# Spreading each place's auxiliary units around the probability-times-context step on three engines, with an earlier start for the setup transposes

A Trainium2 kernel in raw Bass, reviewed for correctness before it was run.

## The reference

~~~python
import numpy as np
import jax
import jax.numpy as jnp
def _softmax(x, axis=-1):
    return jax.nn.softmax(x, axis=axis)
def _gelu(x):
    return jax.nn.gelu(x, approximate=True)
def _silu(x):
    return jax.nn.silu(x)
def _sigmoid(x):
    return jax.nn.sigmoid(x)
def _layernorm(x, axis=-1, eps=1e-05):
    m = jnp.mean(x, axis=axis, keepdims=True)
    v = jnp.var(x, axis=axis, keepdims=True)
    return (x - m) / jnp.sqrt(v + eps)
def _scatter_add(tgt, idx, src, axis=0):
    return tgt.at[idx].add(src)
def _segment_sum(src, seg, n):
    return jax.ops.segment_sum(src, seg, n)
kernel_name = 'mk_flamingo_gated_d1_seqx_r8_492b33'
def setup_inputs(seed: int=0):
    np.random.seed(seed)
    _w = jnp.asarray
    def _rec_inputs():
        import jax
        import jax.numpy as jnp
        _rk = jax.random.key(seed)
        x = 7.22e-05 + 1 * jax.random.normal(jax.random.fold_in(_rk, 1), (16, 100, 128), jnp.float32)
        _lenS = 100 - jax.random.randint(jax.random.fold_in(_rk, 7), (16,), 0, max(1, 100 // 4) + 1, jnp.int32)
        _lenS2 = 1444 - jax.random.randint(jax.random.fold_in(_rk, 8), (16,), 0, max(1, 1444 // 4) + 1, jnp.int32)
        _ctx_768P = jax.random.normal(jax.random.fold_in(_rk, 11), (16, 16, 96), jnp.float32)
        _ctx_768c = jax.random.dirichlet(jax.random.fold_in(_rk, 511), 0.3 * jnp.ones((16,), jnp.float32), (16, 1444))
        _ctx_768t = jnp.einsum('bsk,bkd->bsd', _ctx_768c, _ctx_768P)
        _ctx_768t = _ctx_768t * jax.lax.rsqrt(jnp.mean(jnp.square(_ctx_768t)) + 1e-12) * 0.953939
        ctx_768 = -0.000191848 + 0.999787 * (_ctx_768t + 0.3 * jax.random.normal(jax.random.fold_in(_rk, 611), (16, 1444, 96), jnp.float32))
        _g = jax.random.normal(jax.random.fold_in(_rk, 9001), (2, 1), jnp.float32)
        _g = jnp.sign(_g) * jnp.maximum(jnp.abs(_g), 1.0) + (_g == 0) * 1.0
        g_xattn = _g[0]
        g_ffn = _g[1]
        return (x, ctx_768, g_xattn, g_ffn)
    x, ctx_768, g_xattn, g_ffn = _rec_inputs()
    def _L0_xattn_setup():
        import jax, jax.numpy as jnp
        import numpy as np
        HEADS = 16
        DIM_HEAD = 64
        QUERY_DIM = 128
        CONTEXT_DIM = 96
        INNER = HEADS * DIM_HEAD
        SCALE = DIM_HEAD ** (-0.5)
        key = jax.random.key(seed)
        ks = jax.random.split(key, 7)
        B, Sq, Skv = (4, 256, 256)
        x = jax.random.normal(ks[0], (B, Sq, QUERY_DIM), dtype=jnp.float32)
        context = jax.random.normal(ks[1], (B, Skv, CONTEXT_DIM), dtype=jnp.float32)
        w_q = jax.random.normal(ks[2], (QUERY_DIM, INNER), dtype=jnp.float32) / np.sqrt(QUERY_DIM)
        w_k = jax.random.normal(ks[3], (CONTEXT_DIM, INNER), dtype=jnp.float32) / np.sqrt(CONTEXT_DIM)
        w_v = jax.random.normal(ks[4], (CONTEXT_DIM, INNER), dtype=jnp.float32) / np.sqrt(CONTEXT_DIM)
        w_o = jax.random.normal(ks[5], (INNER, QUERY_DIM), dtype=jnp.float32) / np.sqrt(INNER)
        b_o = jax.random.normal(ks[6], (QUERY_DIM,), dtype=jnp.float32) * 0.02
        return {'x': x, 'context': context, 'w_q': w_q, 'w_k': w_k, 'w_v': w_v, 'w_o': w_o, 'b_o': b_o}
    _L0_xattn_all = _L0_xattn_setup()
    _L0_xattn_in = {k: v for k, v in _L0_xattn_all.items() if k in ('w_q', 'w_k', 'w_v', 'w_o', 'b_o')}
    del _L0_xattn_all
    def _L0_ffn_setup():
        import jax, jax.numpy as jnp
        import numpy as np
        D_MODEL = 128
        N_HEADS = 16
        D_HEAD = D_MODEL // N_HEADS
        N_EXPERTS = 8
        TOP_K = 2
        D_FF = 256
        EPS = 1e-06
        def rmsnorm(x, w):
            return x * jax.lax.rsqrt(jnp.mean(x * x, axis=-1, keepdims=True) + EPS) * w
        def swiglu(x, w_gate, w_up, w_down):
            return jax.nn.silu(x @ w_gate) * (x @ w_up) @ w_down
        key = jax.random.key(seed)
        ks = jax.random.split(key, 16)
        s = 0.02
        B, S = (2, 256)
        return {'X': jax.random.normal(ks[0], (B, S, D_MODEL), dtype=jnp.float32), 'norm1_w': jnp.ones((D_MODEL,), jnp.float32), 'norm2_w': jnp.ones((D_MODEL,), jnp.float32), 'wq': jax.random.normal(ks[1], (D_MODEL, D_MODEL), jnp.float32) * s, 'wk': jax.random.normal(ks[2], (D_MODEL, D_MODEL), jnp.float32) * s, 'wv': jax.random.normal(ks[3], (D_MODEL, D_MODEL), jnp.float32) * s, 'wo': jax.random.normal(ks[4], (D_MODEL, D_MODEL), jnp.float32) * s, 'router_w': jax.random.normal(ks[5], (D_MODEL, N_EXPERTS), jnp.float32) * s, 'sh_gate': jax.random.normal(ks[6], (D_MODEL, D_FF), jnp.float32) * s, 'sh_up': jax.random.normal(ks[7], (D_MODEL, D_FF), jnp.float32) * s, 'sh_down': jax.random.normal(ks[8], (D_FF, D_MODEL), jnp.float32) * s, 'e_gate': jax.random.normal(ks[9], (N_EXPERTS, D_MODEL, D_FF), jnp.float32) * s, 'e_up': jax.random.normal(ks[10], (N_EXPERTS, D_MODEL, D_FF), jnp.float32) * s, 'e_down': jax.random.normal(ks[11], (N_EXPERTS, D_FF, D_MODEL), jnp.float32) * s}
    _L0_ffn_all = _L0_ffn_setup()
    _L0_ffn_in = {k: v for k, v in _L0_ffn_all.items() if k in ('norm1_w', 'norm2_w', 'wq', 'wk', 'wv', 'wo', 'router_w', 'sh_gate', 'sh_up', 'sh_down', 'e_gate', 'e_up', 'e_down')}
    del _L0_ffn_all
    return {'x': x, 'ctx_768': ctx_768, 'g_xattn': g_xattn, 'g_ffn': g_ffn, 'L0_xattn_w_q': _L0_xattn_in['w_q'], 'L0_xattn_w_k': _L0_xattn_in['w_k'], 'L0_xattn_w_v': _L0_xattn_in['w_v'], 'L0_xattn_w_o': _L0_xattn_in['w_o'], 'L0_xattn_b_o': _L0_xattn_in['b_o'], 'L0_ffn_norm1_w': _L0_ffn_in['norm1_w'], 'L0_ffn_norm2_w': _L0_ffn_in['norm2_w'], 'L0_ffn_wq': _L0_ffn_in['wq'], 'L0_ffn_wk': _L0_ffn_in['wk'], 'L0_ffn_wv': _L0_ffn_in['wv'], 'L0_ffn_wo': _L0_ffn_in['wo'], 'L0_ffn_router_w': _L0_ffn_in['router_w'], 'L0_ffn_sh_gate': _L0_ffn_in['sh_gate'], 'L0_ffn_sh_up': _L0_ffn_in['sh_up'], 'L0_ffn_sh_down': _L0_ffn_in['sh_down'], 'L0_ffn_e_gate': _L0_ffn_in['e_gate'], 'L0_ffn_e_up': _L0_ffn_in['e_up'], 'L0_ffn_e_down': _L0_ffn_in['e_down']}
def reference(x, ctx_768, g_xattn, g_ffn, L0_xattn_w_q, L0_xattn_w_k, L0_xattn_w_v, L0_xattn_w_o, L0_xattn_b_o, L0_ffn_norm1_w, L0_ffn_norm2_w, L0_ffn_wq, L0_ffn_wk, L0_ffn_wv, L0_ffn_wo, L0_ffn_router_w, L0_ffn_sh_gate, L0_ffn_sh_up, L0_ffn_sh_down, L0_ffn_e_gate, L0_ffn_e_up, L0_ffn_e_down):
    import jax
    import jax.numpy as jnp
    def _L0_xattn_ref(x, context, w_q, w_k, w_v, w_o, b_o):
        import jax, jax.numpy as jnp
        import numpy as np
        HEADS = 16
        DIM_HEAD = 64
        QUERY_DIM = 128
        CONTEXT_DIM = 96
        INNER = HEADS * DIM_HEAD
        SCALE = DIM_HEAD ** (-0.5)
        B, Sq, _ = x.shape
        Skv = context.shape[1]
        q = (x @ w_q).reshape(B, Sq, HEADS, DIM_HEAD).transpose(0, 2, 1, 3)
        k = (context @ w_k).reshape(B, Skv, HEADS, DIM_HEAD).transpose(0, 2, 1, 3)
        v = (context @ w_v).reshape(B, Skv, HEADS, DIM_HEAD).transpose(0, 2, 1, 3)
        sim = jnp.einsum('bhid,bhjd->bhij', q, k) * SCALE
        attn = jax.nn.softmax(sim, axis=-1)
        out = jnp.einsum('bhij,bhjd->bhid', attn, v)
        out = out.transpose(0, 2, 1, 3).reshape(B, Sq, INNER)
        return out @ w_o + b_o
    def _L0_ffn_ref(X, norm1_w, norm2_w, wq, wk, wv, wo, router_w, sh_gate, sh_up, sh_down, e_gate, e_up, e_down):
        import jax, jax.numpy as jnp
        import numpy as np
        D_MODEL = 128
        N_HEADS = 16
        D_HEAD = D_MODEL // N_HEADS
        N_EXPERTS = 8
        TOP_K = 2
        D_FF = 256
        EPS = 1e-06
        def rmsnorm(x, w):
            return x * jax.lax.rsqrt(jnp.mean(x * x, axis=-1, keepdims=True) + EPS) * w
        def swiglu(x, w_gate, w_up, w_down):
            return jax.nn.silu(x @ w_gate) * (x @ w_up) @ w_down
        B, S, d = X.shape
        scale = 1.0 / jnp.sqrt(jnp.asarray(D_HEAD, X.dtype))
        h = rmsnorm(X, norm1_w)
        q = (h @ wq).reshape(B, S, N_HEADS, D_HEAD)
        k = (h @ wk).reshape(B, S, N_HEADS, D_HEAD)
        v = (h @ wv).reshape(B, S, N_HEADS, D_HEAD)
        scores = jnp.einsum('bshd,bthd->bhst', q, k) * scale
        attn = jax.nn.softmax(scores, axis=-1)
        ctx = jnp.einsum('bhst,bthd->bshd', attn, v).reshape(B, S, d)
        X = X + ctx @ wo
        h2 = rmsnorm(X, norm2_w).reshape(B * S, d)
        logits = h2 @ router_w
        probs = jax.nn.softmax(logits, axis=-1)
        topw, topi = jax.lax.top_k(probs, TOP_K)
        topw = jax.nn.softmax(topw, axis=-1)
        combine = jnp.sum(jax.nn.one_hot(topi, N_EXPERTS, dtype=h2.dtype) * topw[..., None], axis=1)
        shared = swiglu(h2, sh_gate, sh_up, sh_down)
        gate = jnp.einsum('td,edf->etf', h2, e_gate)
        up = jnp.einsum('td,edf->etf', h2, e_up)
        eout = jnp.einsum('etf,efd->etd', jax.nn.silu(gate) * up, e_down)
        spec = jnp.einsum('etd,te->td', eout, combine)
        moe_out = (shared + spec).reshape(B, S, d)
        return X + moe_out
    x = x + jnp.tanh(g_xattn[0]) * _L0_xattn_ref(_layernorm(x, axis=-1), ctx_768, L0_xattn_w_q, L0_xattn_w_k, L0_xattn_w_v, L0_xattn_w_o, L0_xattn_b_o)
    x = x + jnp.tanh(g_ffn[0]) * _L0_ffn_ref(_layernorm(x, axis=-1), L0_ffn_norm1_w, L0_ffn_norm2_w, L0_ffn_wq, L0_ffn_wk, L0_ffn_wv, L0_ffn_wo, L0_ffn_router_w, L0_ffn_sh_gate, L0_ffn_sh_up, L0_ffn_sh_down, L0_ffn_e_gate, L0_ffn_e_up, L0_ffn_e_down)
    return x
_drawn_inputs = setup_inputs
def setup_inputs(seed=0):
    import zlib
    import numpy as np
    out = dict(_drawn_inputs(seed))
    spreads = {'L0_ffn_norm1_w': (1.0, 0.6), 'L0_ffn_norm2_w': (1.0, 0.6)}
    factors = {'L0_xattn_b_o': 3.652, 'L0_ffn_wq': 8.0, 'L0_ffn_wk': 8.0}
    for name, (base, spread) in spreads.items():
        noise = np.random.default_rng([zlib.crc32(name.encode()), seed]).standard_normal(out[name].shape)
        drawn = base * np.exp(spread * noise) if base else spread * noise
        out[name] = jnp.asarray(drawn.astype(out[name].dtype))
    for name, factor in factors.items():
        out[name] = (out[name] * factor).astype(out[name].dtype)
    return out
~~~

## The kernel before

This version passed the check below.

Parts that the change does not touch are left out, as marked.

~~~python
from contextlib import ExitStack
from math import log
import concourse.bass as bass
from concourse import mybir
F32 = mybir.dt.float32
F16 = mybir.dt.float16
ALU = mybir.AluOpType
ACT = mybir.ActivationFunctionType
AX = mybir.AxisListType
LN_EPS = 1e-5
RMS_EPS = 1e-6
P = 128
def flamingo_kernel(nc, x, ctx, g_xattn, g_ffn, w_q, w_k, w_v, w_o, b_o, norm1_w, norm2_w,
                    wq, wk, wv, wo, router_w, sh_gate, sh_up, sh_down, e_gate, e_up, e_down, out):
    B, S, D = x.shape
    KV, C = ctx.shape[1:]
    DH = 64
    H = w_q.shape[1] // DH
    DS = D // H
    E, _, F = e_gate.shape
    NF = F // P
    FULL = KV // P
    REM = KV - FULL * P
    CH = FULL + 1
    HALF = H // 2
    GW = 4 * S
    ROWS = H * S
    UNITS = 2 * CH
    RT = -(-ROWS // P)
    MW = 512
    MP = -(-KV // MW)
    SHIFT = 10 * log(2.0) * DH ** 0.5
    YB = [(0, 1, 2), (3, 4, 5), (6, 7)]
    YW = D + 1
    plan = {i: [] for i in range(UNITS)}
    for n, i in enumerate((3, 4, 5)):
        plan[i].append(("y1", n))
# ... lines 38 to 49 left out
    NPU = RT * MP
# ... lines 51 to 53 left out
    PREP = [("t", n) for n in range(3)] + [("q", n) for n in range(4)] + \
           [("p", n) for n in range(NPU)] + [("m", 0)]
    LAST = [("y1", n) for n in range(3)] + [("ln", 0), ("xf", 0)] + [("f", n) for n in range(13)] + \
           [("rs", 0), ("h2", 0), ("f", 13)]
    NO_BANK = ("ln", "xf", "rs", "h2")
    KINDS_FIRST = ("y0", "t", "q", "p", "m")
    KINDS_LAST = ("y0", "y1", "f") + NO_BANK
    flat = [u for i in range(UNITS) for u in plan[i] if u[0] not in NO_BANK]
    A = len(flat)
    A_FIRST = sum(u[0] in KINDS_FIRST for u in flat)
    A_LAST = sum(u[0] in KINDS_LAST for u in flat)
    AT_FIRST = len(PREP)
    AT_LOOP = AT_FIRST + A_FIRST
    END = AT_LOOP + A * (B - 2) + A_LAST
    TOTAL = END + sum(u[0] not in NO_BANK for u in LAST)
    def numbered(units):
        k, at = 0, {}
        for u in units:
            at[u] = k
            k += u[0] not in NO_BANK
        return at
    def steps(kind):
        kinds = {"first": KINDS_FIRST, "last": KINDS_LAST}.get(kind)
        by_place = [[u for u in plan[i] if kinds is None or u[0] in kinds] for i in range(UNITS)]
        return by_place, numbered([u for us in by_place for u in us])
    def aux_base(b, kind):
        return {"prep": 0, "first": AT_FIRST, "end": END}.get(kind, None if isinstance(b, str) else (b - 1) * A + AT_LOOP)
    ODD = {"prep": 0, "first": AT_FIRST % 2, "odd": AT_LOOP % 2, "even": (AT_LOOP + A) % 2,
           "last": (AT_LOOP + A * (B - 2)) % 2, "end": END % 2}
    def batch_of(unit, b):
        return b + {"t": 1, "q": 1, "p": 1, "m": 1, "y0": 0}.get(unit[0], -1)
    F_STEPS = ["stats", "aggr", "xf", "h", "qT", "v", "mx0", "mx1", "mx2", "mx3", "rc",
               "stats2", "aggr2", "h2"]
    NFS = len(F_STEPS)
    P_STEPS = ["var+eps", "rstd", "rstd2", "ms", "ms+eps", "r", "rr", "mean2", "ms2", "ms2+eps", "r2"]
    NPS = len(P_STEPS)
    SET_POOL = ["-1/2", "zero ident", "ident", "zero ident16", "ident16", "lnr", "Nh right", "Nh below",
                "Nh corner", "ones cT0", "pad c_hi0", "ones c_hi0", "pad c_lo0", "ones cT1", "pad c_hi1",
                "ones c_hi1", "pad c_lo1", "mx", "ones v9", "ones mask", "mask above", "head_mask",
                "n1", "wg", "wu", "rw"]
    SET_DVE = ["sum", "mean", "centred", "square", "sumsq", "lnvar", "xln", "bot", "wqT", "wkT", "wvT",
               "xlnT0", "xlnT1", "Mh0", "Mh1", "Nh0", "Nh1", "xlnT2", "xlnT3", "x1"]
    SET_PE = ["wqT", "wkT", "wvT", "xlnT0", "xlnT1", "Mh", "Nh", "xlnT2", "xlnT3"]
    Y_STEPS = 8
    EU = (E + 1) * NF
    with ExitStack() as stack:
        def sb(name, shape, dt=F32):
            return stack.enter_context(nc.sbuf_tensor(name, shape, dt))
        def sem(name):
            return stack.enter_context(nc.semaphore(name))
        ident = sb("ident", [P, P])
        ident16 = sb("ident16", [P, P], F16)
        head_mask = sb("head_mask", [P, H])
        minus_half = sb("minus_half", [P, H])
# ... lines 108 to 113 left out
        ctx_nat = sb("ctx_nat", [P, CH, C])
        c_hi = [sb(f"c_hi{q}", [P, CH, P], F16) for q in range(2)]
        c_lo = [sb(f"c_lo{q}", [P, CH, P], F16) for q in range(2)]
        cT_hi = [sb(f"cT_hi{q}", [C + 1, KV], F16) for q in range(2)]
# ... lines 118 to 121 left out
        p_hi = sb("p_hi", [P, 3, 2, GW], F16)
        p_lo = sb("p_lo", [P, 3, 2, GW], F16)
        acc_sb = [sb(f"acc_sb{g}", [C + 1, 2, GW]) for g in range(2)]
        mx = sb("mx", [P, RT, MP])
# ... lines 126 to 159 left out
        psum = stack.enter_context(nc.psum_tensor("psum", [P, 8, 512], F32))
        ACCB, AUXB = 4, 6
# ... lines 162 to 176 left out
        def pcol(name):
            k = P_STEPS.index(name)
            return ps[:, k:k + 1]
        def set_wait(eng, signal, order, name):
            eng.wait_ge(signal, order.index(name) + 1)
        def wait_apart(eng, signal, value):
# ... lines 183 to 196 left out
        def wait_past(eng, signal, value):
            if not (isinstance(value, int) and value == 0):
                eng.wait_ge(signal, value)
        def run_aux(aux, units, b, kind, parity):
            at = {"prep": numbered(PREP), "end": numbered(LAST)}.get(kind) or steps(kind)[1]
            base = aux_base(b, kind)
# ... lines 203 to 218 left out
        NSPLIT = 4
        W_LOADS, E_LOADS = 13, 2 * 2 + E + 1 + 2
        T_SUB, T_D = 2, 2 + 3 + E + 11 + 1
# ... lines 222 to 246 left out
        def _(sp):
# ... lines 248 to 280 left out
            def body(b, kind, parity):
# ... lines 282 to 286 left out
                if kind != "first":
                    sp.wait_ge(scores, b * UNITS)
                send_row(b + 1, 1 - parity, aux_base(b, kind) + steps(kind)[1][("m", 0)])
            batches(sp, body)
# ... lines 291 to 296 left out
        def _(pool):
            g = nc.gpsimd
            def step(name, ins):
                ins.then_inc(set_pool, 1)
                set_wait(pool, set_pool, SET_POOL, name)
            def select(t, base, pattern, cm, op, fill):
                return g.affine_select(out=t[:, :], in_=t[:, :], compare_op=op, fill=fill, base=base,
# ... lines 304 to 308 left out
            step("ident16", select(ident16, 0, [[-1, P]], 1, ALU.not_equal, 1.0))
            set_wait(pool, set_dve, SET_DVE, "lnvar")
            step("lnr", g.tensor_tensor(lnr[:, :], lnvar[:, :], minus_half[0:S, :], ALU.pow))
            step("Nh right", g.memset(Nh[:, :, D:YW], 0.0))
            step("Nh below", g.memset(Nh[C:C + 1, :, 0:D], 0.0))
            step("Nh corner", g.memset(Nh[C:C + 1, :, D:YW], 1.0))
            for q in range(2):
                step(f"ones cT{q}", g.memset(cT_hi[q][C:C + 1, :], 1.0))
                step(f"pad c_hi{q}", g.memset(c_hi[q][:, :, C:P], 0.0))
                step(f"ones c_hi{q}", g.memset(c_hi[q][:, :, C:C + 1], 1.0))
                step(f"pad c_lo{q}", g.memset(c_lo[q][:, :, C:P], 0.0))
            step("mx", g.memset(mx[:, :, :], 0.0))
# ... lines 321 to 324 left out
            def split_ctx(b, kind, parity):
                wait_apart(pool, ctx_in, (b + 1) * 32)
                if kind not in ("prep", "first"):
                    wait_apart(pool, pv, (b - 1) * UNITS)
                for n, (r, js) in enumerate(((P, slice(0, FULL)), (REM, slice(FULL, CH)))):
                    g.tensor_copy(c_hi[parity][0:r, js, 0:C], ctx_nat[0:r, js, :]).then_inc(split, 1)
                    pool.wait_ge(split, b * NSPLIT + (2 * n + 1))
                    g.tensor_tensor(c_lo[parity][0:r, js, 0:C], ctx_nat[0:r, js, :],
                                    c_hi[parity][0:r, js, 0:C], ALU.subtract).then_inc(split, 1)
            def small(c, name, ins):
                ins.then_inc(pool_step, 1)
                wait_apart(pool, pool_step, p_at(c, name))
            def norms(c):
                half = minus_half[0:S, 0:1]
                var = aggr[:, 1:2]
                wait_apart(pool, f_step, f_at(c, "aggr"))
                small(c, "var+eps", g.tensor_scalar(pcol("var+eps"), var, LN_EPS, None, ALU.add))
                small(c, "rstd", g.tensor_tensor(pcol("rstd"), pcol("var+eps"), half, ALU.pow))
                small(c, "rstd2", g.tensor_tensor(pcol("rstd2"), pcol("rstd"), pcol("rstd"), ALU.mult))
                small(c, "ms", g.tensor_tensor(pcol("ms"), pcol("rstd2"), var, ALU.mult))
                small(c, "ms+eps", g.tensor_scalar(pcol("ms+eps"), pcol("ms"), RMS_EPS, None, ALU.add))
                small(c, "r", g.tensor_tensor(pcol("r"), pcol("ms+eps"), half, ALU.pow))
                small(c, "rr", g.tensor_tensor(pcol("rr"), pcol("r"), pcol("rstd"), ALU.mult))
                pool.wait_ge(f_step, f_at(c, "aggr2"))
                small(c, "mean2", g.tensor_tensor(pcol("mean2"), aggr2[:, 0:1], aggr2[:, 0:1], ALU.mult))
                small(c, "ms2", g.tensor_tensor(pcol("ms2"), pcol("mean2"), aggr2[:, 1:2], ALU.add))
                small(c, "ms2+eps", g.tensor_scalar(pcol("ms2+eps"), pcol("ms2"), RMS_EPS, None, ALU.add))
                small(c, "r2", g.tensor_tensor(pcol("r2"), pcol("ms2+eps"), half, ALU.pow))
            split_ctx(0, "prep", 0)
            step("n1", g.tensor_scalar(sw[:, 0:3, :], sw[:, 0:3, :], n1[:, 0:1], None, ALU.mult))
            pool.wait_ge(e_in, 16 * E_LOADS)
            for name, w in (("wg", wg[:, :, :]), ("wu", wu[:, :, :]), ("rw", rw[:, :])):
                step(name, g.tensor_scalar(w, w, n2[:, 0:1], None, ALU.mult))
            def body(b, kind, parity):
                if kind != "last":
                    split_ctx(b + 1, kind, 1 - parity)
                if kind != "first":
                    norms(b - 1)
            batches(pool, body)
            norms(B - 1)
        @block.tensor
        def _(pe):
            mm = nc.tensor.matmul
            tr = nc.tensor.transpose
            pe.wait_ge(w_in, 16 * W_LOADS)
            set_wait(pe, set_pool, SET_POOL, "lnr")
            for a in range(H // 2):
                t = tr(psum[:, a // 4, (a % 4) * D:(a % 4) * D + D], wq_nat[:, a * P:(a + 1) * P], ident[:, :])
            t.then_inc(set_pe, 1)
            for k, w in enumerate((wk_nat, wv_nat)):
                for a in range(H // 2):
                    t = tr(psum[:, 2 + 2 * k + a // 4, (a % 4) * C:(a % 4) * C + C],
                           w[:, a * P:(a + 1) * P], ident[0:C, 0:C])
                t.then_inc(set_pe, 1)
            set_wait(pe, set_dve, SET_DVE, "xln")
            for g in range(2):
                for k in range(4):
                    t = tr(psum[:, AUXB + g, k * S:(k + 1) * S], xc[:, 4 * g + k, :], ident[0:S, 0:S])
                t.then_inc(set_pe, 1)
            set_wait(pe, set_dve, SET_DVE, "wkT")
            for r in range(2):
                for a in range(H // 2):
                    rs = slice(DH * r, DH * r + DH)
                    t = mm(psum[:, 2 * r + a // 4, (a % 4) * C:(a % 4) * C + C], wqT[rs, a, :], wkT[rs, a, :],
                           start=True, stop=True)
            t.then_inc(set_pe, 1)
            set_wait(pe, set_dve, SET_DVE, "xlnT1")
            for r in range(2):
                for a in range(H // 2):
# ... lines 394 to 396 left out
            t.then_inc(set_pe, 1)
            set_wait(pe, set_dve, SET_DVE, "Mh1")
            for g in range(2, 4):
                for k in range(4):
                    t = tr(psum[:, g - 2, k * S:(k + 1) * S], xc[:, 4 * g + k, :], ident[0:S, 0:S])
                t.then_inc(set_pe, 1)
            set_wait(pe, set_dve, SET_DVE, "xlnT3")
            set_wait(pe, set_pool, SET_POOL, "head_mask")
            def score_unit(b, parity, i):
                g, j = divmod(i, CH)
                cols, m = kc(j)
                if isinstance(b, int) and b == 0 and i < 2:
                    pass
                else:
                    pe.wait_ge(probs_hi, b * UNITS + (i - 1))
                if i == 0:
                    pe.wait_ge(row_in, (b + 1) * 32)
                s = i % 2
                outs = [psum[0:m, 2 * s + k, 0:GW] for k in range(2)]
                qs = [slice((2 * g + k) * GW, (2 * g + k + 1) * GW) for k in range(2)]
                for k in range(2):
                    mm(outs[k], cT_hi[parity][:, cols], qk_hi[parity][:, qs[k]], start=True, stop=False)
                for k in range(2):
                    mm(outs[k], cT_hi[parity][0:C, cols], qk_lo[parity][:, qs[k]], start=False, stop=False)
                for k in range(2):
                    t = mm(outs[k], cT_lo[parity][:, cols], qk_hi[parity][0:C, qs[k]], start=False, stop=True)
                t.then_inc(scores, 1)
            def pv_unit(b, parity, i):
                j = i % CH
                m = kc(j)[1]
                pe.wait_ge(probs_lo, b * UNITS + (i + 1))
                if i == 0:
                    pe.wait_ge(split, (b + 1) * NSPLIT)
                if j == 0 and not (isinstance(b, int) and b == 0 and i == 0):
                    pe.wait_ge(acc_out, b * 2 + i // CH)
                outs = [psum[:, ACCB + k, 0:GW] for k in range(2)]
                for w, p in ((c_hi, p_hi), (c_hi, p_lo), (c_lo, p_hi)):
                    for k in range(2):
                        t = mm(outs[k], w[parity][0:m, j, :], p[0:m, i % 3, k, :],
                               start=(j == 0 and w is c_hi and p is p_hi), stop=(j == CH - 1 and w is c_lo))
                t.then_inc(pv, 1)
            def aux(seq, par, unit, b, parity, before):
                kind, n = unit
                if kind in NO_BANK:
                    return
                if not (isinstance(seq, int) and seq < 2):
                    pe.wait_ge(aux_free, seq - 1)
                bank = psum[:, AUXB + par, :]
                if kind == "t":
                    if n == 0:
                        pe.wait_ge(ctx_in, (b + 1) * 32)
                    for k in range(4):
                        m = kc(4 * n + k)[1]
                        t = tr(bank[0:C, k * P:k * P + m], ctx_nat[0:m, 4 * n + k, :], ident[0:m, 0:m])
                elif kind == "q":
                    for k in range(4):
                        t = mm(bank[0:C, k * S:(k + 1) * S], Mh[:, 4 * n + k, :], xlnT[:, tok(b)],
                               start=True, stop=True)
                elif kind == "p":
                    rt, part = divmod(n, MP)
                    if n == 0:
                        pe.wait_ge(aux_free, seq)
                    r = rows_of(rt)
                    w = min(MW, KV - part * MW)
                    t = mm(bank[0:r, 0:w], qk_hi[parity][0:C, rt * P:rt * P + r],
                           cT_hi[parity][0:C, part * MW:part * MW + w], start=True, stop=True)
                elif kind == "m":
                    pe.wait_ge(max_step, (b + 1) * 2)
                    t = tr(bank[0:RT, 0:P // 2].bitcast(F16), mneg[:, :], ident16[:, :])
                elif kind in ("y0", "y1"):
                    half = int(kind[1])
                    if n == 0:
                        pe.wait_ge(acc_out, b * 2 + (half + 1))
                    for k, h in enumerate(YB[n]):
                        t = mm(bank[0:S, k * YW:(k + 1) * YW], acc_sb[half][:, h // 4, (h % 4) * S:(h % 4 + 1) * S],
                               Nh[:, half * HALF + h, :], start=True, stop=True)
                elif n == 0:
                    pe.wait_ge(f_step, f_at(b, "h"))
                    t = tr(bank[:, 0:S], hn[:, :], ident[0:S, 0:S])
                elif n == 1:
                    pe.wait_ge(aux_free, before(("f", 0)) + 1)
                    mm(bank[:, 0:S], sw[:, 0, :], hT[:, :], start=True, stop=True)
                    mm(bank[:, P:P + S], sw[:, 1, :], hT[:, :], start=True, stop=True)
                    t = mm(bank[0:S, 2 * P:3 * P], hT[:, :], sw[:, 2, :], start=True, stop=True)
                elif n < 6:
                    if n == 2:
                        pe.wait_ge(aux_free, before(("f", 1)) + 1)
                    t = mm(bank[0:S, 0:GW], qT[:, :], kbd[:, 4 * (n - 2):4 * (n - 1), :].rearrange("p a s -> p (a s)"),
                           start=True, stop=True)
                elif n < 10:
                    pe.wait_ge(exp_out, b * 4 + (n - 5))
                    for k in range(4):
                        t = tr(bank[0:S, k * S:(k + 1) * S], ex[:, n - 6, k, :], ident[0:S, 0:S])
                elif n == 10:
                    pe.wait_ge(aux_free, before(("f", 9)) + 1)
                    for h in range(H):
                        t = mm(bank[0:S, h * (DS + 1):(h + 1) * (DS + 1)], pT[:, h // 4, (h % 4) * S:(h % 4 + 1) * S],
                               v9[:, h, :], start=True, stop=True)
                elif n == 11:
                    pe.wait_ge(aux_free, before(("f", 10)) + 1)
                    t = tr(bank[:, 0:S], sctx[:, :, :].rearrange("p h d -> p (h d)"), ident[0:S, 0:S])
                elif n == 12:
                    pe.wait_ge(aux_free, before(("f", 11)) + 1)
                    t = mm(bank[0:S, 0:D], sctxT[:, :], sw[:, 3, :], start=True, stop=True)
                else:
                    pe.wait_ge(f_step, f_at(b, "h2"))
                    t = tr(bank[:, 0:S], hn2[:, :], ident[0:S, 0:S])
                t.then_inc(aux_full, 1)
            run_aux(aux, PREP, 0, "prep", 0)
            def body(b, kind, parity):
                for i in range(UNITS):
                    score_unit(b, parity, i)
                    run_aux(aux, steps(kind)[0][i], b, kind, parity)
                    if i >= 2:
                        pv_unit(b, parity, i - 2)
                    elif kind != "first":
                        pv_unit(b - 1, 1 - parity, UNITS - 2 + i)
            batches(pe, body)
            for i in (UNITS - 2, UNITS - 1):
                pv_unit(B - 1, 1, i)
            run_aux(aux, LAST, B, "end", 0)
            pe.wait_ge(aux_free, TOTAL)
            set_wait(pe, set_pool, SET_POOL, "rw")
            for b in range(B):
                t = mm(psum[0:S, ACCB + 1, b * E:(b + 1) * E], h2T[:, tok(b)], rw[:, :], start=True, stop=True)
            t.then_inc(logit_full, 1)
            def gate_up(q, n):
                e, f = divmod(n, NF)
                wait_past(pe, hid, q * EU + max(n - 1, 0))
                for k, w in enumerate((wg, wu)):
                    t = mm(psum[:, 2 * (n % 2) + k, 0:GW], w[:, e, f * P:(f + 1) * P], h2T[:, cut(q, GW)],
                           start=True, stop=True)
                t.then_inc(gu_full, 1)
            def down(q, n):
                e, f = divmod(n, NF)
                pe.wait_ge(hid, q * EU + (n + 1))
                if f == 0 and e >= 2:
                    pe.wait_ge(sum2, q * 4 * (E + 1) + 4 * (e - 1))
                elif f == 0:
                    wait_past(pe, sum2, q * 4 * (E + 1))
                for k in range(4):
                    t = mm(psum[0:S, AUXB + e % 2, k * D:(k + 1) * D], hidden[:, n % 3, k * S:(k + 1) * S],
                           wd[:, e, f, :], start=(f == 0 and k == 0), stop=(f == NF - 1 and k == 3),
                           skip_group_check=True)
                t.then_inc(down_full, 1)
# ... lines 542 to 549 left out
        def _(act):
# ... lines 551 to 554 left out
            def evac_hi(seq, par, unit, parity):
                kind, n = unit
                act.wait_ge(aux_full, seq + 1)
                if kind == "t":
                    w = min(512, KV - 512 * n)
                    a(cT_hi[parity][0:C, 512 * n:512 * n + w], psum[0:C, AUXB + par, 0:w], ACT.Copy).then_inc(hi_out, 1)
                else:
                    a(qk_hi[parity][0:C, GW * n:GW * (n + 1)], psum[0:C, AUXB + par, 0:GW], ACT.Copy).then_inc(hi_out, 1)
            def probs(b, i):
                m = kc(i % CH)[1]
                act.wait_ge(scores, b * UNITS + (i + 1))
                if not (isinstance(b, int) and b == 0 and i < 3):
                    act.wait_ge(probs_lo, b * UNITS + (i - 2))
                    act.wait_ge(pv, b * UNITS + (i - 2))
                src = psum[0:m, 2 * (i % 2):2 * (i % 2) + 2, 0:GW]
                a(p32[0:m, i % 3, :, :], src, ACT.Exp, scale=DH ** -0.5)
                a(p_hi[0:m, i % 3, :, :], src, ACT.Exp, scale=DH ** -0.5).then_inc(probs_hi, 1)
            def acc_evac(b, half):
                act.wait_ge(pv, b * UNITS + (half + 1) * CH)
                a(acc_sb[half][:, :, :], psum[0:C + 1, ACCB:ACCB + 2, 0:GW], ACT.Copy).then_inc(acc_out, 1)
            def self_exp(seq, c, g):
                act.wait_ge(aux_free, seq + 1)
                a(ex[:, g, :, :], ex[:, g, :, :], ACT.Exp, scale=DS ** -0.5).then_inc(exp_out, 1)
            def aux(seq, par, unit, b, parity, before):
                if unit[0] in ("t", "q"):
                    evac_hi(seq, par, unit, parity)
                elif unit[0] == "f" and 2 <= unit[1] < 6:
                    self_exp(seq, b, unit[1] - 2)
            run_aux(aux, PREP, 0, "prep", 0)
            def body(b, kind, parity):
                for i in range(UNITS):
                    probs(b, i)
                    if i == 2 and kind not in ("first", "last"):
                        act.wait_ge(scores, b * UNITS)
                    run_aux(aux, steps(kind)[0][i], b, kind, parity)
                    if i == 1 and kind != "first":
                        acc_evac(b - 1, 1)
                    if i == CH + 1:
                        acc_evac(b, 0)
            batches(act, body)
            acc_evac(B - 1, 1)
            run_aux(aux, LAST, B, "end", 0)
            act.wait_ge(top, T_SUB)
            a(rt_p[:, :, :], rt_p[:, :, :], ACT.Exp).then_inc(silu_out, 1)
            act.wait_ge(top, T_D)
            a(rt_e[:, :], rt_e[:, :], ACT.Exp).then_inc(silu_out, 1)
            def group(q):
                for n in range(EU):
                    act.wait_ge(gu_full, q * EU + (n + 1))
                    wait_past(act, hid, q * EU + max(n - 2, 0))
                    a(silu[:, n % 3, :], psum[:, 2 * (n % 2), 0:GW], ACT.Silu).then_inc(silu_out, 1)
            groups(act, group)
        @block.vector
        def _(dve):
            v = nc.vector
            tt, ts, stt, cp = v.tensor_tensor, v.tensor_scalar, v.scalar_tensor_tensor, v.tensor_copy
            def step(name, ins, wait=True):
                ins.then_inc(set_dve, 1)
                if wait:
                    set_wait(dve, set_dve, SET_DVE, name)
            def per_token(t):
                return t.unsqueeze(2).broadcast_to([S, B, D])
            dve.wait_ge(w_in, 16 * W_LOADS)
            step("sum", v.tensor_reduce(lnsum[:, :], x1[:, :, :], AX.X, ALU.add))
            step("mean", ts(lnsum[:, :], lnsum[:, :], 1.0 / D, None, ALU.mult))
            step("centred", tt(xc[:, :, :], x1[:, :, :], per_token(lnsum[:, :]), ALU.subtract))
            step("square", tt(sqb[:, :, :], xc[:, :, :], xc[:, :, :], ALU.mult))
            step("sumsq", v.tensor_reduce(lnvar[:, :], sqb[:, :, :], AX.X, ALU.add))
            step("lnvar", ts(lnvar[:, :], lnvar[:, :], 1.0 / D, LN_EPS, ALU.mult, ALU.add))
            set_wait(dve, set_pool, SET_POOL, "lnr")
            step("xln", tt(xc[:, :, :], xc[:, :, :], per_token(lnr[:, :]), ALU.mult))
            dve.wait_ge(set_act, 1)
            step("bot", ts(bot[:, :], bo[:, :], tx[0:S, 0:1], None, ALU.mult))
            set_wait(dve, set_pe, SET_PE, "wqT")
            step("wqT", cp(wqT[:, :, :].rearrange("p (a k) d -> p a (k d)", a=2), psum[:, 0:2, :]))
            set_wait(dve, set_pe, SET_PE, "wkT")
            step("wkT", cp(wkT[:, :, :].rearrange("p (a k) c -> p a (k c)", a=2), psum[:, 2:4, 0:4 * C]))
            set_wait(dve, set_pe, SET_PE, "wvT")
            step("wvT", cp(wvT[:, :, :].rearrange("p (a k) c -> p a (k c)", a=2), psum[:, 4:6, 0:4 * C]))
            for g in range(2):
                set_wait(dve, set_pe, SET_PE, f"xlnT{g}")
                step(f"xlnT{g}", cp(xlnT[:, g * GW:(g + 1) * GW], psum[:, AUXB + g, 0:GW]))
            Mh_r = Mh[:, :, :].rearrange("p (a r) c -> p r a c", r=2)
            Nh_r = Nh[0:C, :, :].rearrange("p (a r) c -> p r a c", r=2)
            set_wait(dve, set_pe, SET_PE, "Mh")
            for r in range(2):
                cp(Mh_r[:, r, 0:4, :], psum[:, 2 * r, 0:4 * C].rearrange("p (k c) -> p k c", c=C))
                step(f"Mh{r}", cp(Mh_r[:, r, 4:8, :],
                                  psum[:, 2 * r + 1, 0:4 * C].rearrange("p (k c) -> p k c", c=C)))
            set_wait(dve, set_pe, SET_PE, "Nh")
            for r in range(2):
                for h in range(2):
# ... lines 647 to 650 left out
            for g in range(2, 4):
                set_wait(dve, set_pe, SET_PE, f"xlnT{g}")
                step(f"xlnT{g}", cp(xlnT[:, g * GW:(g + 1) * GW], psum[:, g - 2, 0:GW]))
            step("x1", tt(x1[:, :, :], x1[:, :, :], bot[:, :].unsqueeze(1).broadcast_to([S, B, D]), ALU.add))
            set_wait(dve, set_pool, SET_POOL, "head_mask")
            def probs_rest(b, i):
                m = kc(i % CH)[1]
                dve.wait_ge(probs_hi, b * UNITS + (i + 1))
                if not (isinstance(b, int) and b == 0 and i < 3):
                    dve.wait_ge(pv, b * UNITS + (i - 2))
                tt(p_lo[0:m, i % 3, :, :], p32[0:m, i % 3, :, :], p_hi[0:m, i % 3, :, :],
                   ALU.subtract).then_inc(probs_lo, 1)
            def f_inc(ins, c, name, wait=False):
                ins.then_inc(f_step, 1)
                if wait:
                    wait_apart(dve, f_step, f_at(c, name))
            def aux(seq, par, unit, b, parity, before):
                kind, n = unit
                bank = psum[:, AUXB + par, :]
# ... lines 670 to 690 left out
                if kind in ("t", "q"):
# ... lines 692 to 699 left out
                    tt(lo, bank[0:C, 0:w], hi, ALU.subtract).then_inc(aux_free, 1)
                    return
                dve.wait_ge(aux_full, seq + 1)
                if kind == "p":
# ... lines 704 to 708 left out
                    if n == NPU - 1:
# ... lines 710 to 712 left out
                        ts(mneg[:, :], mx_row[:, :], -1.0, SHIFT, ALU.mult, ALU.add).then_inc(max_step, 1)
                elif kind == "m":
                    if not (isinstance(b, int) and b == 0):
                        dve.wait_ge(row_in, b * 32)
                    cp(mrow[:, :], bank[0:RT, 0:P // 2].bitcast(F16)).then_inc(aux_free, 1)
                elif kind in ("y0", "y1"):
                    half = int(kind[1])
                    at = half * Y_STEPS + sum(len(YB[k]) for k in range(n)) + 1
                    nh = len(YB[n])
                    heads = bank[0:S, 0:nh * YW].rearrange("p (k w) -> p k w", w=YW)
                    xb = x1[:, bat(b), :].squeeze(1)
                    dve.wait_ge(aux_free, seq)
                    v.reciprocal(y_rc[:, 0:nh], heads[:, :, D]).then_inc(y_step, 1)
                    for k in range(nh):
                        dve.wait_ge(y_step, b * (2 * Y_STEPS) + (at + k))
                        stt(xb, heads[:, k, 0:D], y_rc[:, k:k + 1], xb, ALU.mult, ALU.add)\
                            .then_inc(y_step if k < nh - 1 else aux_free, 1)
                elif n == 0:
                    cp(hT[:, :], bank[:, 0:S]).then_inc(aux_free, 1)
                elif n == 1:
                    f_inc(cp(qT[:, :], bank[:, 0:S]), b, "qT")
                    f_inc(cp(v9[:, :, 0:DS], bank[0:S, 2 * P:3 * P].rearrange("p (h d) -> p h d", d=DS)), b, "v")
                    tt(kbd[:, :, :], bank[:, P:P + S].unsqueeze(1).broadcast_to([P, H, S]),
                       head_mask[:, :].unsqueeze(2).broadcast_to([P, H, S]), ALU.mult).then_inc(aux_free, 1)
                elif n < 6:
                    g = n - 2
                    sc = bank[0:S, 0:GW].rearrange("p (k s) -> p k s", s=S)
                    f_inc(v.tensor_reduce(mx4[:, g, :], sc, AX.X, ALU.max), b, f"mx{g}", True)
                    tt(ex[:, g, :, :], sc, mx4[:, g, :].unsqueeze(2).broadcast_to([S, 4, S]),
                       ALU.subtract).then_inc(aux_free, 1)
                elif n < 10:
                    cp(pT[:, n - 6, :], bank[0:S, 0:GW]).then_inc(aux_free, 1)
                elif n == 10:
                    o9 = bank[0:S, 0:H * (DS + 1)].rearrange("p (h d) -> p h d", d=DS + 1)
                    f_inc(v.reciprocal(s_rc[:, :], o9[:, :, DS]), b, "rc", True)
                    tt(sctx[:, :, :], o9[:, :, 0:DS], s_rc[:, :].unsqueeze(2).broadcast_to([S, H, DS]),
                       ALU.mult).then_inc(aux_free, 1)
                elif n == 11:
                    cp(sctxT[:, :], bank[:, 0:S]).then_inc(aux_free, 1)
                elif n == 12:
                    tt(x2[:, bat(b), :].squeeze(1), bank[0:S, 0:D], xf[:, :], ALU.add).then_inc(aux_free, 1)
                else:
                    cp(h2T[:, tok(b)], bank[:, 0:S]).then_inc(aux_free, 1)
            run_aux(aux, PREP, 0, "prep", 0)
            def body(b, kind, parity):
                for i in range(UNITS):
                    run_aux(aux, steps(kind)[0][i], b, kind, parity)
                    probs_rest(b, i)
            batches(dve, body)
            run_aux(aux, LAST, B, "end", 0)
            count = [0]
            def link(ins):
                count[0] += 1
                ins.then_inc(top, 1)
                dve.wait_ge(top, count[0])
            def be(t):
                return t.unsqueeze(2).broadcast_to([S, B, E])
            logits = psum[0:S, ACCB + 1, 0:B * E].rearrange("p (b e) -> p b e", e=E)
            dve.wait_ge(logit_full, 1)
            link(v.tensor_reduce(rt_m[:, :], logits, AX.X, ALU.max))
            link(tt(rt_p[:, :, :], logits, be(rt_m[:, :]), ALU.subtract))
            assert count[0] == T_SUB
            dve.wait_ge(silu_out, 1)
            link(v.tensor_reduce(rt_m[:, :], rt_p[:, :, :], AX.X, ALU.add))
            link(v.reciprocal(rt_m[:, :], rt_m[:, :]))
            link(tt(rt_p[:, :, :], rt_p[:, :, :], be(rt_m[:, :]), ALU.mult))
            for e in range(E):
                link(v.memset(rt_no[:, :, e:e + 1], float(E - e)))
            for s, top_p in ((0, rt_a), (1, rt_b)):
                link(v.tensor_reduce(top_p[:, :], rt_p[:, :, :], AX.X, ALU.max))
                link(tt(rt_s[s][:, :, :], rt_p[:, :, :], be(top_p[:, :]), ALU.is_equal))
# ... lines 784 to 790 left out
            dve.wait_ge(silu_out, 2)
            link(ts(rt_a[:, :], rt_e[:, :], 1.0, None, ALU.add))
            link(v.reciprocal(rt_a[:, :], rt_a[:, :]))
            link(tt(rt_b[:, :], rt_a[:, :], rt_e[:, :], ALU.mult))
# ... lines 795 to 810 left out
            def group(q):
                for n in range(EU):
                    hidden_unit(q, n)
                    if n >= 3 and n % 2 == 1:
                        add_expert(q, (n - 3) // 2)
                add_expert(q, E)
# ... lines 817 to 820 left out
_INS = ["x", "ctx_768", "g_xattn", "g_ffn", "L0_xattn_w_q", "L0_xattn_w_k", "L0_xattn_w_v", "L0_xattn_w_o",
# ... lines 822 to 824 left out
_OUTS = [((16, 100, 128), "float32")]
def kernel(**inputs):
# ... lines 827 to 832 left out
    for name in _INS:
        a = _np.ascontiguousarray(inputs[name])
        arrays[f"in_{name}_dram"] = a
        args.append(nc.dram_tensor(f"in_{name}_dram", a.shape, _mybir.dt.from_np(a.dtype), kind="ExternalInput").ap())
    for i, (shape, dtype) in enumerate(_OUTS):
        dt = _mybir.dt.from_np(_np.dtype(dtype))
        args.append(nc.dram_tensor(f"out_{i}_dram", shape, dt, kind="ExternalOutput").ap())
# ... lines 840 to 843 left out
~~~

## The change

Each of the 24 places in a batch now has its auxiliary units cut into three runs. TensorE issues the second run between the `p_lo` matmuls and the `c_lo` matmuls of a `pv_unit`, and the third run after it, so it has other work while VectorE drains the auxiliary banks. VectorE takes `probs_rest` one place later, between the first and second runs, and finishes the last one after the batches. TensorE's first setup transposes wait only for the identity matrices rather than for the layernorm scale.

~~~diff
--- before.py
+++ after.py
@@ -74,9 +74,11 @@
         return at
     def steps(kind):
         kinds = {"first": KINDS_FIRST, "last": KINDS_LAST}.get(kind)
         by_place = [[u for u in plan[i] if kinds is None or u[0] in kinds] for i in range(UNITS)]
-        return by_place, numbered([u for us in by_place for u in us])
+        at = numbered([u for us in by_place for u in us])
+        thirds = [[us[len(us) * k // 3:len(us) * (k + 1) // 3] for k in range(3)] for us in by_place]
+        return thirds, at
     def aux_base(b, kind):
         return {"prep": 0, "first": AT_FIRST, "end": END}.get(kind, None if isinstance(b, str) else (b - 1) * A + AT_LOOP)
     ODD = {"prep": 0, "first": AT_FIRST % 2, "odd": AT_LOOP % 2, "even": (AT_LOOP + A) % 2,
            "last": (AT_LOOP + A * (B - 2)) % 2, "end": END % 2}
@@ -366,9 +368,9 @@
         def _(pe):
             mm = nc.tensor.matmul
             tr = nc.tensor.transpose
             pe.wait_ge(w_in, 16 * W_LOADS)
-            set_wait(pe, set_pool, SET_POOL, "lnr")
+            set_wait(pe, set_pool, SET_POOL, "ident16")
             for a in range(H // 2):
                 t = tr(psum[:, a // 4, (a % 4) * D:(a % 4) * D + D], wq_nat[:, a * P:(a + 1) * P], ident[:, :])
             t.then_inc(set_pe, 1)
             for k, w in enumerate((wk_nat, wv_nat)):
@@ -420,9 +422,9 @@
                     mm(outs[k], cT_hi[parity][0:C, cols], qk_lo[parity][:, qs[k]], start=False, stop=False)
                 for k in range(2):
                     t = mm(outs[k], cT_lo[parity][:, cols], qk_hi[parity][0:C, qs[k]], start=False, stop=True)
                 t.then_inc(scores, 1)
-            def pv_unit(b, parity, i):
+            def pv_unit(b, parity, i, between=lambda: None):
                 j = i % CH
                 m = kc(j)[1]
                 pe.wait_ge(probs_lo, b * UNITS + (i + 1))
                 if i == 0:
@@ -433,8 +435,10 @@
                 for w, p in ((c_hi, p_hi), (c_hi, p_lo), (c_lo, p_hi)):
                     for k in range(2):
                         t = mm(outs[k], w[parity][0:m, j, :], p[0:m, i % 3, k, :],
                                start=(j == 0 and w is c_hi and p is p_hi), stop=(j == CH - 1 and w is c_lo))
+                    if w is c_hi and p is p_lo:
+                        between()
                 t.then_inc(pv, 1)
             def aux(seq, par, unit, b, parity, before):
                 kind, n = unit
                 if kind in NO_BANK:
@@ -505,13 +509,19 @@
             run_aux(aux, PREP, 0, "prep", 0)
             def body(b, kind, parity):
                 for i in range(UNITS):
                     score_unit(b, parity, i)
-                    run_aux(aux, steps(kind)[0][i], b, kind, parity)
+                    one, two, three = steps(kind)[0][i]
+                    run_aux(aux, one, b, kind, parity)
+                    def middle():
+                        run_aux(aux, two, b, kind, parity)
                     if i >= 2:
-                        pv_unit(b, parity, i - 2)
+                        pv_unit(b, parity, i - 2, middle)
                     elif kind != "first":
-                        pv_unit(b - 1, 1 - parity, UNITS - 2 + i)
+                        pv_unit(b - 1, 1 - parity, UNITS - 2 + i, middle)
+                    else:
+                        middle()
+                    run_aux(aux, three, b, kind, parity)
             batches(pe, body)
             for i in (UNITS - 2, UNITS - 1):
                 pv_unit(B - 1, 1, i)
             run_aux(aux, LAST, B, "end", 0)
@@ -585,9 +595,10 @@
                 for i in range(UNITS):
                     probs(b, i)
                     if i == 2 and kind not in ("first", "last"):
                         act.wait_ge(scores, b * UNITS)
-                    run_aux(aux, steps(kind)[0][i], b, kind, parity)
+                    for third in steps(kind)[0][i]:
+                        run_aux(aux, third, b, kind, parity)
                     if i == 1 and kind != "first":
                         acc_evac(b - 1, 1)
                     if i == CH + 1:
                         acc_evac(b, 0)
@@ -755,11 +766,18 @@
                     cp(h2T[:, tok(b)], bank[:, 0:S]).then_inc(aux_free, 1)
             run_aux(aux, PREP, 0, "prep", 0)
             def body(b, kind, parity):
                 for i in range(UNITS):
-                    run_aux(aux, steps(kind)[0][i], b, kind, parity)
-                    probs_rest(b, i)
+                    one, two, three = steps(kind)[0][i]
+                    run_aux(aux, one, b, kind, parity)
+                    if i:
+                        probs_rest(b, i - 1)
+                    elif kind != "first":
+                        probs_rest(b - 1, UNITS - 1)
+                    run_aux(aux, two, b, kind, parity)
+                    run_aux(aux, three, b, kind, parity)
             batches(dve, body)
+            probs_rest(B - 1, UNITS - 1)
             run_aux(aux, LAST, B, "end", 0)
             count = [0]
             def link(ins):
                 count[0] += 1
~~~

## The check

The check is the build for the chip, then a run in the instruction-level simulator with its race detector on. The run must end, and the outputs must be finite and agree with the reference within bounds. The ways it can end:

A. it passes
B. a data race: two accesses to the same memory (SBUF, PSUM or DRAM) that nothing orders, a PSUM bank conflict among them
C. a semaphore race: a wait that different increments can meet, or an increment or clear that is not ordered with a wait and can change what the wait sees
D. deadlock or hang: instructions wait on each other for ever, whether the build finds the cycle, the simulator stops, or the run times out
E. NaN or inf turns up in an output or on the way
F. wrong values: finite, but they differ from the reference by more than the check allows
G. a read of memory that was never written or still holds another tile's data, or an access out of bounds
H. the build refuses the kernel: no space, an operand or instruction that the hardware rules do not allow, or a check of the builder such as low-precision accumulation
I. the chip stops the program with an error

## The review, before the run

Sizes: KV = 1444 gives CH = 12 and UNITS = 24. RT = 13 and MP = 3, so NPU = 39. A steady batch carries 67 banked units: 3 t, 4 q, 39 p, 1 m, 3 y0, 3 y1 and 14 f.

**Numbering.** `thirds` cuts with `len*k//3`. One unit gives (0,0,1), two give (0,1,1), and no unit is lost or repeated. `at` still comes from the uncut order. All three engines run one, two, three in turn, so `seq` and the bank parity still agree. `run_aux` was already called on per-place sublists.

**Least trusted place: the delayed `probs_rest`, as a deadlock risk.**
- At place i TensorE's `pv_unit(i-2)` waits `probs_lo >= b*UNITS + (i-1)`, which is `probs_rest(i-2)`. VectorE now runs that at place i-1, after `one(i-1)`. TensorE issued `one(i-1)` a place earlier, so there is no cycle.
- `probs_rest(i-1)` needs `probs_hi` from `probs(i-1)`. It also needs `pv >= b*UNITS + (i-3)`, which is `pv_unit(i-4)`, issued at TensorE's place i-2.
- `probs(i)` needs `probs_rest(i-3)`, at VectorE's place i-2, and `pv_unit(i-3)`, at TensorE's place i-1. That `pv_unit` now contains `two(i-1)`. Whatever ScalarE owes `two(i-1)` is in its calls of place i-1 or before, ahead of `probs(i)`.
- A t or q unit in `one(i)` makes VectorE wait for ScalarE's aux of place i, behind `probs(i)`. The inputs of `probs(i)` are score i and the two above, all reached without VectorE passing `one(i)`.

**Batch edges.**
- `probs_rest(b - 1, UNITS - 1)` runs at place 0, and `pv_unit(b-1, 23)` wants it at place 1.
- In the first batch place 0 skips it. After the batches `probs_rest(B - 1, UNITS - 1)` supplies the 384th increment, which the final `pv_unit` waits for.
- With b symbolic the waits become 24b and 24b-3. The old code already had symbolic b with small negative offsets.
- For i < 2 in the first batch the `else: middle()` branch still issues the second run.

**acc_sb and y units.** `acc_evac(b, 0)` follows ScalarE's aux at place 13 and needs `pv_unit(11)`, also at TensorE's place 13. A y0 unit there would already have hung in the old order, where aux preceded `pv_unit`. The y1 units sit at 3, 4 and 5, after `acc_evac(b-1, 1)` at place 1.

**PSUM.** `between()` breaks into an open accumulation group in banks 4 and 5. Aux units write banks 6 and 7, and scores write 0 to 3. The Trainium skill's PSUM page confines a starting matmul's clear to its own 2 KiB bank and quadrants, so the open sums survive. These groups already stayed open across aux work. Bank reuse still waits `aux_free >= seq - 1`.

**p32, p_hi and p_lo.** There are three slots, with reuse guarded by the unchanged `probs_lo` and `pv` waits in `probs` and `probs_rest`.

**VectorE depending on itself.** Could an aux pair have been ordered only by a `probs_rest` between them? `PREP` and `LAST` run t, q, p, m, y1, ln, xf, f, rs and h2 through the same code with no `probs_rest` in between, and y0 shares y1's code. The visible cases wait explicitly, such as `dve.wait_ge(aux_free, seq)` in the y units.

**Next-batch buffers.** `cT_hi`/`qk_hi` overwrites stay behind ScalarE's `scores` wait at i == 2. `c_hi` stays behind Pool's `pv` wait. The m row still gates score 0 through `row_in`.

**Setup wait.** "ident16" is value 5 of `set_pool`, which Pool raises serially, and "ident" is value 3. The first transposes read `wq_nat`, `wk_nat`, `wv_nat` and `ident`; the weights are covered by `w_in >= 208`. They write banks 0 to 5, which nobody uses earlier. The xln transposes still wait "xln", which follows "lnr".

**Closures and numerics.** `middle` is called within its own iteration, exactly once per `pv_unit`. `t` inside `aux` is a separate local. No operand or accumulation order changes, so values stay the same.

The remaining risk is in elided lines: `run_aux`'s body and VectorE's waits for the units without a bank.

A 0.88, B 0.04, C 0.01, D 0.04, E 0.005, F 0.01, G 0.005, H 0.005, I 0.005.

Forecast: A.

## The result

The version passed the check.

## Which parts matter

Each of these was run through the same check:

- the change without its part at lines 78 to 78 (from `return by_place, numbered([u for us in by_place for u in us])`) of the kernel before: was refused by the build ("ValueError: not enough values to unpack (expected 3, got 0) /   line 365, in flamingo_kernel: @block.tensor /   line 522, in _: batches(pe, body)")
- the change without its part at lines 370 to 370 (from `set_wait(pe, set_pool, SET_POOL, "lnr")`) of the kernel before: passed the check

## Why

**The cut must keep unit order and count.** `at = numbered([u for us in by_place for u in us])` is taken before the cut, and the slices `len(us) * k // 3` to `len(us) * (k + 1) // 3` meet end to end. Each unit therefore appears once with its old `seq` and bank parity. TensorE, ScalarE and VectorE all walk the three runs in the same order, so `aux_full` and `aux_free` count as before.

The run without the `steps` part shows that its consumers depend on it. The build failed with "not enough values to unpack (expected 3, got 0)", because a place with no units then gave an empty list. The new code gives three empty lists there. That run shows an interface dependence; it says nothing about synchronisation.

**Work inside an unfinished `pv_unit`.** On TensorE, `between()` stands before `t.then_inc(pv, 1)`. At place i, nothing the second run waits for may need `pv_unit(i-2)` to finish.
- VectorE may first have to pass `probs_rest(i-1)`. That needs `pv >= b*UNITS + (i-3)`, so the last unit needed is `pv_unit(i-4)`.
- ScalarE may first have to pass `probs(i)`. It waits for `pv >= b*UNITS + (i-2)`, so the last unit needed is `pv_unit(i-3)`, finished at TensorE's place i-1.
- `acc_evac(b, 0)` does need the open unit at place 13, `pv_unit(11)`. On ScalarE it stands after the auxiliary units of place 13, so they do not wait behind it.

**The delayed `probs_rest`.** At place i, `pv_unit(i-2)` waits for `probs_lo >= b*UNITS + (i-1)`. VectorE supplies that at place i-1, after a first run that TensorE issued at its own place i-1. The wait points back in code order.

A larger delay would leave less room. Suppose `probs_rest(i-2)` stood after the second run of place i. On TensorE, the `probs_lo` wait at the head of `pv_unit(i-2)` comes before `between()`. On VectorE, the second run would come before `probs_rest(i-2)`. Where that run holds a banked unit, TensorE would wait for `probs_lo` and VectorE for that unit, for ever (not run).

**The batch edges.** VectorE gives 23 increments of `probs_lo` in the first batch and 24 in each of the other fifteen, or 383. `probs_rest(B - 1, UNITS - 1)` after the batches makes 384. TensorE's last `pv_unit(B - 1, 1, i)`, with i = 23, waits for 15*24 + 24 = 384.

Two slips here would hang (not run). Without the added call, TensorE stops at that wait. With the call after `run_aux(aux, LAST, B, "end", 0)`, VectorE would wait in `LAST` for units that TensorE issues only after its final `pv_unit`, while TensorE waits for the call.

**PSUM.** The open sums are in banks 4 and 5 (`ACCB + k`). Auxiliary units write `AUXB + par`, bank 6 or 7. The Trainium skill's page "PSUM — Partial Sum Buffer" says that a group's starting matmul clears written-bits only within its own bank and quadrants. The units run inside `pv_unit` therefore leave the partial sums alone. An auxiliary bank that reached 4 or 5 would break this (not run).

**The setup wait.** "ident16" is the fifth name in `SET_POOL`, after "ident", and `step` raises the count one at a time. The first transposes read weights covered by `w_in` and `ident`. The later transposes of `xc` still wait for "xln", whose step on VectorE follows its wait for "lnr". The check passes with either wait, so the rest of the change does not rest on this part.

**Not settled.** The passing run shows that the whole works, but it does not isolate the delay, the tail call or `else: middle()`. Most of `run_aux`, the body of `batches`, and VectorE's code for units without a bank are not printed, so that part of the argument rests on the pass.

## On a chip

The pass says nothing of time: no run shown tells whether the interleaving or the earlier setup start makes the kernel faster. The PSUM page says that the chip reports accesses by two engines to one bank and quadrant at the same time as an error, and raises no error when written-bits are cleared wrongly. Here the bank numbers in the code keep auxiliary units away from the open sums, but no chip run is shown.

## The review in hindsight

The forecast was right. The deciding step was the trace of the delayed `probs_rest`: "VectorE now runs that at place i-1, after `one(i-1)`. TensorE issued `one(i-1)` a place earlier, so there is no cycle." The count of the last increment was the other necessary check: "`probs_rest(B - 1, UNITS - 1)` supplies the 384th increment".

One step was thinner than the rest. The third run now follows `pv_unit(i-2)` on TensorE, so ScalarE's auxiliary calls for it wait behind that unit. The review did not trace this by itself. It closes the same way: `pv_unit(i-2)` needs `probs_rest(i-2)` from VectorE's place i-1. Where j is 0 it also needs `acc_evac` from ScalarE's place 1 or 13, ahead of TensorE's places 2 and 14.

The review treated the setup wait as safe on its own, and the run with the old wait, which also passed, shows that the rest of the change does not need it. The earlier wait without the rest of the change was not run.

## What to carry to other kernels

When work is moved inside a step that signals only at its end, list everything the moved work waits for, through every engine, and check that none of it needs that end signal. When a producer is shifted by one trip, recount its increments at both ends and check where the tail call stands relative to what follows. When a helper's return shape changes, check every caller against it: here the build refused the new callers with the old helper. Before interleaving matmuls that start a group of their own into an open accumulation group, check that their outputs share no PSUM bank and quadrant with the open group.
